# A change to a kernel

A Trainium2 kernel in Tile. Each change is traced through the code before it is run; then its result is given, and at the end why.

## The inputs

From the reference program:

~~~python
kernel_name = 'mk_pixart_seq_d1_seqx_r4_8f379d'
~~~

The reference program's inputs, by name, type and shape:

~~~text
x: float32 [8, 512, 256]
cond_1024: float32 [8, 256]
ctx_1024: float32 [8, 64, 256]
L0_xcond_ln_gamma: float32 [256]
L0_xcond_ln_beta: float32 [256]
L0_xcond_Wq: float32 [256, 256]
L0_xcond_Wk: float32 [256, 256]
L0_xcond_Wv: float32 [256, 256]
L0_xcond_router_W: float32 [768, 3]
L0_xcond_router_b: float32 [3]
L0_xcond_e_w1: float32 [3, 768, 512]
L0_xcond_e_b1: float32 [3, 512]
L0_xcond_e_w2: float32 [3, 512, 256]
L0_xcond_e_b2: float32 [3, 256]
L0_xcond_gate_w1: float32 [768, 256]
L0_xcond_gate_b1: float32 [256]
L0_xcond_gate_w2: float32 [256, 256]
L0_xcond_gate_b2: float32 [256]
L0_xcond_out_w: float32 [256, 256]
L0_xcond_out_b: float32 [256]
~~~

## The kernel

This version passes the check below. Parts that the changes do not touch are left out, as marked.

~~~python
from contextlib import ExitStack
import concourse.bass as bass
import concourse.tile as tile
from concourse import mybir
from concourse.masks import make_identity
from concourse._compat import with_exitstack
F32 = mybir.dt.float32
AF = mybir.ActivationFunctionType
ALU = mybir.AluOpType
AX = mybir.AxisListType
PSUM = bass.MemoryType.PSUM
@with_exitstack
def kernel_body(
    ctx: ExitStack,
    tc: tile.TileContext,
    x: bass.AP,
    cond: bass.AP,
    context: bass.AP,
    ln_gamma: bass.AP,
    ln_beta: bass.AP,
    Wq: bass.AP,
    Wk: bass.AP,
# ... lines 23 to 36 left out
):
    nc = tc.nc
    P = 128
    B, T, H = x.shape
    CT = context.shape[1]
    E, C3, RH = e_w1.shape
    KH = H // P
    NT = T // P
    RC = RH // P
    NE = E * RC
    NCH = NE + H // P
    G0 = E * RH
    R0 = G0 + H
    ED = E - 1
    NP = B // 2
    LN_EPS = 1e-5
    SCALE = float(H) ** -0.5
    const = ctx.enter_context(tc.tile_pool(name="const", bufs=1))
    dram = ctx.enter_context(tc.tile_pool(name="dram", bufs=2, space=bass.MemoryType.DRAM))
    setup = ctx.enter_context(tc.tile_pool(name="setup", bufs=2))
    xpool = ctx.enter_context(tc.tile_pool(name="xpool", bufs=2))
    npool = ctx.enter_context(tc.tile_pool(name="npool", bufs=2))
    work = ctx.enter_context(tc.tile_pool(name="work", bufs=2))
    hpool = ctx.enter_context(tc.tile_pool(name="hpool", bufs=1))
    psum = ctx.enter_context(tc.tile_pool(name="psum", bufs=1, space=PSUM))
    spare = []
    bank_of = {}
    def bank(i, name):
        ps = psum.tile([P, 512], F32, tag=f"b{i}", name=name)
        bank_of[ps.name] = i
        return ps
    def spares(*banks):
        spare[:] = banks
    def misc(name):
        spare.append(spare.pop(0))
        return bank(spare[-1], name)
    spares(4, 6, 7)
    def h_tile(i, g, name):
        return hpool.tile([P, RC, T], F32, tag=f"h{i}{g}", name=name)
    ident = const.tile([P, P], F32, tag="ident", name="ident")
    make_identity(nc, ident)
    eps_t = const.tile([P, 1], F32, tag="eps_t", name="eps_t")
    warm_t = const.tile([P, 1], F32, tag="warm_t", name="warm_t")
    def load_table(func):
        nc.scalar.activation(warm_t, warm_t, func)
    x_sb = {}
    TB = 32
    NH = T // 2
    NJ = NH // TB
    SIDES = [(i, h) for i in range(2) for h in range(2)]
    def side(i, h):
        q = (2 * i + h) * TB
        return slice(q, q + TB)
    def tile_rows(rows, a, h):
        lo = h * NH + a * P
        return rows[lo : lo + P, :].rearrange("(j r) d -> r j d", r=TB)
    def load_x(b):
        x_sb[b] = xpool.tile([P, NT, H], F32, tag="x", name=f"x_{b}")
        j, a = b // 2, b % 2
        if j == 0:
            rows = x[b].rearrange("(t p) d -> p t d", p=P)
            for ts in [slice(t, t + 1) for t in range(NT)] if a == 0 else [slice(0, NT)]:
                nc.sync.dma_start(x_sb[b][:, ts, :], rows[:, ts, :])
            return
        for i, h in SIDES:
            nc.sync.dma_start(x_sb[b][side(i, h), :, :], tile_rows(x[2 * j + i], a, h))
    def load_x_blocks(b):
        S["xb", b] = xpool.tile([P, KH, T], F32, tag="xb", name=f"xb_{b}")
        load_blocks(S["xb", b], x[b])
    def rows_of(w):
        return w.rearrange("(k p) n -> p k n", p=P)
    def pairs_of(w):
        return w.rearrange("(p k) n -> p k n", p=P)
    NX = B * CT // P
    HK = KH * RH
    def scratch(i, g, name):
        return h_tile(i, g, name).rearrange("p r t -> p (r t)")
    def by_k(flat, n):
        return flat.rearrange("p (k n) -> p k n", n=n)
# ... lines 116 to 126 left out
    NL = 2 * P + H
# ... lines 128 to 137 left out
    NR = NE + 5 * KH + E * KH
    anchor = slice(2 * H, 3 * H)
    rb_c = const.tile([ED, 2], F32, tag="rb_c", name="rb_c")
# ... lines 141 to 156 left out
    def load_router():
        rb_rows = router_b.rearrange("(e o) -> e o", o=1)
        nc.gpsimd.dma_start(rw, rows_of(router_W))
        nc.gpsimd.dma_start(rb_c[:, 0:1], rb_rows[1:, :])
        nc.gpsimd.dma_start(rb_c[:, 1:], rb_rows[0:1, :].to_broadcast([ED, 1]))
    rwd = const.tile([P, 3 * KH, ED], F32, tag="rwd", name="rwd")
    w1 = const.tile([P, 2 * KH, R0 + ED], F32, tag="w1", name="w1")
    ws = const.tile([P, 3, R0 // (2 * P), P], F32, tag="ws", name="ws")
    S1, S2, S4 = range(3)
    def load_first(g):
        src, n = (e_w1[g], RH) if g < E else (gate_w1, H)
        cs = slice(g * RH, g * RH + n)
        nc.sync.dma_start(w1[:, KH:, cs], rows_of(src[H : 2 * H, :]))
        nc.sync.dma_start(w1[:, :KH, cs], rows_of(src[:H, :]))
    def load_anchor(g):
        src = e_w1[g] if g < E else gate_w1
        nc.sync.dma_start(wa[g], rows_of(src[anchor, :]))
    def combine(a, sums, add):
        (a11, a12), (a21, a22) = a
        s1, s2, s4 = sums
        add(s1, a21, a22, ALU.add)
        add(s2, s1, a11, ALU.subtract)
        add(a21, a11, a21, ALU.subtract)
        add(s4, a12, s2, ALU.subtract)
    def combine_gate():
        combine(
            [[gw2_sb[:, k, i * P : (i + 1) * P] for k in range(2)] for i in range(2)],
            [gw2s[:, s, :] for s in (S1, S2, S4)],
            nc.gpsimd.tensor_tensor,
        )
    def combine_weights(g):
        n = RH if g < E else H
        qs = slice(g * RH // (2 * P), (g * RH + n) // (2 * P))
        a = w1[:, :KH, g * RH : g * RH + n].rearrange("p k (q i c) -> p k q i c", i=2, c=P)
        combine(
            [[a[:, k, :, i, :] for k in range(2)] for i in range(2)],
            [ws[:, s, qs, :] for s in (S1, S2, S4)],
            nc.gpsimd.tensor_tensor,
        )
    cols = const.tile([P, NR], F32, tag="cols", name="cols")
# ... lines 197 to 202 left out
    QB = 32
    condT = const.tile([P, KH, QB], F32, tag="condT", name="condT")
    nc.gpsimd.memset(condT, 0.0)
    vT = const.tile([P, KH, B * CT], F32, tag="vT", name="vT")
    mr = const.tile([P, KH, B, CT], F32, tag="mr", name="mr")
    nc.gpsimd.memset(rw2, 0.0)
    def router_weights():
        nc.gpsimd.tensor_tensor(
            rwd, rw[:, :, 1:], rw[:, :, 0:1].to_broadcast([P, 3 * KH, ED]), ALU.subtract
        )
        nc.gpsimd.tensor_copy(w1[:, KH:, R0:], rwd[:, KH : 2 * KH, :])
        for m in range(KH):
            nc.gpsimd.tensor_copy(mr[:, m, :, 0], rwd[:, m, 0:1].to_broadcast([P, B]))
        nc.gpsimd.tensor_copy(rw2[:, :, 1], rwd[:, :KH, 1])
        nc.gpsimd.tensor_tensor(rb_c[:, 0:1], rb_c[:, 0:1], rb_c[:, 1:], ALU.subtract)
    gg = const.tile([P, H], F32, tag="gg", name="gg")
    turn = [0]
    def either(name):
        turn[0] += 1
        return bank((1, 2, 0, 3)[turn[0] % 4], name)
    ps_wake = []
    def wake(n):
        if not ps_wake:
            ps_wake.append(misc("ps_wake"))
        zeros = nc.const_aps.tensor(0.0, [P, P], F32)
        for _ in range(n):
            nc.tensor.matmul(ps_wake[0][:, :P], zeros, zeros, start=True, stop=True)
    def small_transposes():
        pt = either("pt_rows")
        nc.tensor.transpose(pt[:, :P], rows, ident)
        nc.vector.tensor_copy(cols, pt[:, :NR])
        nc.gpsimd.tensor_copy(b2T[:, :, :E], b2_c.rearrange("p e k -> p k e"))
        nc.vector.tensor_copy(
            condT[:, :, :B], pt[:, NR : NR + KH * B].rearrange("p (b k) -> p k b", k=KH)
        )
    def context_transposes(d):
        pt = either(f"pt_ctx_{d}").rearrange("p (k b t q) -> p k b t q", k=KH, b=B, t=NX // 2)
        for k in range(KH):
            for t in range(NX // 2):
                nc.tensor.transpose(
                    pt[:, k, :, t, :], ctx_sb[:, d * (NX // 2) + t, k : H : KH], ident
                )
        dst = ctxT.rearrange("p k (b h c) -> p (k b) h c", b=B, h=2)[:, :, d, :]
        src = pt.rearrange("p k b t q -> p (k b) (t q)")
        (nc.scalar.copy if d else nc.vector.tensor_copy)(dst, src)
    def transpose_weights(dst, w_sb, name, evacuate, in_order=False):
        pt = either(f"pt_{name}")
# ... lines 250 to 260 left out
    def project(w_sb, src, evacuate, name, ms=range(KH), parts=1):
        def part(t, h):
            return t.rearrange("p (b h c) -> p b h c", b=B, h=parts)[:, :, h, :]
        for m in ms:
            ps = either(f"ps_{name}_{m}")
            for h in range(parts):
                for k in range(KH):
                    nc.tensor.matmul(
                        part(ps, h), w_sb[:, k, m * P : (m + 1) * P], part(src[:, k, :], h),
                        start=(k == 0 and h == 0), stop=(k == KH - 1), skip_group_check=h > 0,
                    )
            evacuate(m, ps)
    def keep_v(m, ps):
        nc.scalar.copy(vT[:, m, :], ps)
    def join_keys():
        ps = either("ps_kq").rearrange("p (m n) -> p m n", n=H)
        for m in range(KH):
            for k in range(KH):
                nc.tensor.matmul(
                    ps[:, m, :], wkT[:, k, m * P : (m + 1) * P], wqT[:, k, :],
                    start=(k == 0), stop=(k == KH - 1),
                )
        nc.scalar.copy(wkqT, ps)
    def keep_m(m, ps):
        ps = ps.rearrange("p (b c) -> p b c", c=CT)
        first = m0[:, m * B : (m + 1) * B]
        nc.scalar.copy(first, ps[:, :, 0])
        nc.vector.tensor_tensor(
            mr[:, m, :, 1:], ps[:, :, 1:], first.unsqueeze(2).to_broadcast([P, B, CT - 1]), ALU.subtract
        )
    rbias = const.tile([P, NP, ED], F32, tag="rbias", name="rbias")
    def row_half(i):
        return slice(i * CT, (i + 1) * CT)
    rbd = dram.tile([2, NP, ED], F32, tag="rbd", name="rbd")
# ... lines 295 to 308 left out
    def store_router_anchor():
        nc.gpsimd.dma_start(rbd.rearrange("i j e -> e (i j)"), rrow)
    def load_router_column():
        nc.gpsimd.dma_start(
            rw_all.rearrange("p d e -> p (d e)"),
            router_W[:H, :].rearrange("d e -> (d e)").partition_broadcast(P),
        )
        nc.gpsimd.dma_start(gamma_all, ln_gamma.partition_broadcast(P))
    def router_column():
        nc.gpsimd.tensor_tensor(gg, rw_all[:, :, ED], rw_all[:, :, 0], ALU.subtract)
        nc.gpsimd.tensor_tensor(gg, gg, gamma_all, ALU.mult)
    def spread_router_bias():
        for i in range(2):
            nc.gpsimd.dma_start(
                rbias[row_half(i), :, :].rearrange("p j e -> p (j e)"),
                rbd[i].rearrange("j e -> (j e)").partition_broadcast(CT),
            )
    def store_router_rows(j):
        S["vrd", j] = dram.tile([2, ED, CT], F32, tag="vrd", name=f"vrd_{j}")
        for i in range(2):
            nc.gpsimd.dma_start(
                S["vrd", j][i].rearrange("e c -> c e"), S["vw", j][row_half(i), R0:]
            )
    def spread_router_rows(j):
        vrd = S.pop(("vrd", j))
        S["vr", j] = work.tile([P, ED, 2, TB], F32, tag="vr", name=f"vr_{j}", bufs=1)
        for i in range(2):
            nc.gpsimd.dma_start(
                S["vr", j][row_half(i), :, :, :].rearrange("p e g c -> p (e g c)"),
                vrd[i].rearrange("e c -> (e c)").partition_broadcast(CT),
            )
    abias = const.tile([P, NCH, B], F32, tag="abias", name="abias")
    ar = {}
    def anchor_rows(g):
        n = RC if g < E else KH
        ps = (either if g == E else misc)(f"ps_ar_{g}")[:, : n * QB]
        for k in range(KH):
            w = wa[g][:, k, :].rearrange("p (c i f) -> p i c f", i=P // QB, f=QB)
            for i in range(P // QB):
                nc.tensor.matmul(
                    ps[i * QB : (i + 1) * QB, :].rearrange("p (c f) -> p c f", f=QB),
                    condT[:, k, :], w[:, i, :, :], start=(k == 0), stop=(k == KH - 1),
                )
        ar[g] = setup.tile([P, n * QB], F32, tag="ar", name=f"ar_{g}")
        nc.vector.transpose(ar[g], ps)
    def anchor_columns(g):
        n = RC if g < E else KH
        cs = slice(g * RC, g * RC + n)
        nc.vector.tensor_tensor(
            abias[:, cs, :],
            ar[g].rearrange("p (c b) -> p c b", b=QB)[:, :, :B],
            b1_c[:, cs].unsqueeze(2).to_broadcast([P, n, B]),
            ALU.add,
        )
    w2o = const.tile([P, NE, H], F32, tag="w2o", name="w2o")
    w2s = const.tile([P, 3, NE // 2, P], F32, tag="w2s", name="w2s")
    b2o = const.tile([P, KH, E], F32, tag="b2o", name="b2o")
    b2T = const.tile([P, KH, QB], F32, tag="b2T", name="b2T")
    nc.gpsimd.memset(b2T, 0.0)
    ow_sb = const.tile([P, KH, H], F32, tag="ow_sb", name="ow_sb")
    gw2_sb = const.tile([P, KH, H], F32, tag="gw2_sb", name="gw2_sb")
    gw2s = const.tile([P, 3, P], F32, tag="gw2s", name="gw2s")
    w2 = {}
    def load_blocks(dst, src):
        for k in range(dst.shape[1]):
            for i in range(P // TB):
                lo = k * P + i * TB
                nc.sync.dma_start(
                    dst[i * TB : (i + 1) * TB, k, :].rearrange("r (j c) -> r j c", c=TB),
                    src[:, lo : lo + TB].rearrange("(j r) c -> r j c", r=TB),
                )
    def late_scratch():
        scr = scratch(1, 1, "scr_wa")
        wa[1], wa[2] = by_k(scr[:, :HK], RH), by_k(scr[:, HK:], RH)
        scr = scratch(0, 2, "scr_w2")
        w2[0], w2[1] = by_k(scr[:, :HK], RH), by_k(scr[:, HK:], RH)
        scr = scratch(1, 2, "scr_w2T")
        w2[2], w2["T"] = by_k(scr[:, :HK], RH), by_k(scr[:, HK:], RH)
    def load_second(e):
        load_blocks(w2[e], e_w2[e])
    def transpose_second(e):
        for k in range(KH):
            nc.vector.transpose(w2["T"][:, k, :], w2[e][:, k, :])
    def second_layer(e):
        w2T = w2["T"]
        for i in range(0, RC, 2):
            ps = misc(f"ps_w2o_{e}_{i}")
            for d in range(2):
                for k in range(KH):
                    nc.tensor.matmul(
                        ps[:, d * H : (d + 1) * H], w2T[:, k, (i + d) * P : (i + d + 1) * P], ow_sb[:, k, :],
                        start=(k == 0), stop=(k == KH - 1),
                    )
            c = e * RC + i
            nc.scalar.copy(w2o[:, c : c + 2, :].rearrange("p c n -> p (c n)"), ps)
    def combine_second(e):
        a = w2o[:, e * RC : (e + 1) * RC, :].rearrange("p (q k) (i c) -> p q k i c", k=2, i=2)
        combine(
            [[a[:, :, k, i, :] for k in range(2)] for i in range(2)],
            [w2s[:, s, e * RC // 2 : (e + 1) * RC // 2, :] for s in (S1, S2, S4)],
            nc.gpsimd.tensor_tensor,
        )
    def second_bias():
# ... lines 412 to 419 left out
        blocks = setup.tile([P, KH * QB], F32, tag="ar", name="b2b")
# ... lines 421 to 427 left out
    S = {}
    unsummed = []
    def aggregate(most=0):
        while len(unsummed) > most:
            nc.vector.bn_aggr(*unsummed.pop(0))
    def statistics(b, t0, t1):
        j, i = b // 2, b % 2
        if b % 2 == 0 and t0 == 0:
            S["mv", j] = work.tile([P, 2, NT, nc.vector.BN_AGGR_DIM], F32, tag="mv", name=f"mv_{j}")
        for t in range(t0, t1):
            st = work.tile([P, nc.vector.BN_STATS_DIM], F32, tag="st", name=f"st_{b}_{t}")
            nc.vector.bn_stats(st, x_sb[b][:, t, :])
            unsummed.append((S["mv", j][:, i, t, :], st))
            aggregate(1)
    def deviation(b):
        aggregate()
        j, i = b // 2, b % 2
        S["sd", b] = work.tile([P, NT], F32, tag="sd", name=f"sd_{b}")
        nc.scalar.activation(S["sd", b], S["mv", j][:, i, :, 1], AF.Sqrt, bias=eps_t)
    def normalize(b, t0=0, t1=NT):
        mv = S["mv", b // 2][:, b % 2]
        if t0 == 0:
            S["rstd", b] = work.tile([P, NT], F32, tag="rstd", name=f"rstd_{b}")
            nc.vector.reciprocal(S["rstd", b], S["sd", b])
        rstd = S["rstd", b]
        xn = x_sb[b]
        for t in range(t0, t1):
            nc.vector.tensor_scalar(
                xn[:, t, :], x_sb[b][:, t, :], mv[:, t, 0:1], rstd[:, t : t + 1], ALU.subtract, ALU.mult
            )
        S["xn", b] = xn
    def scale_x(dst, k, src, vector):
        if vector:
            nc.vector.tensor_scalar(
                dst, src, gamma_c[:, k : k + 1], beta_c[:, k : k + 1], ALU.mult, ALU.add
            )
        else:
            nc.scalar.activation(
                dst, src, AF.Identity, bias=beta_c[:, k : k + 1], scale=gamma_c[:, k : k + 1]
            )
    def transpose_x(b, banks):
        S["nxT", b] = npool.tile([P, KH, T], F32, tag="nxT", name=f"nxT_{b}")
        for k in range(KH):
            pt = banks[k](f"pt_x_{b}_{k}")
            for t in range(NT):
                nc.tensor.transpose(
                    pt[:, t * P : (t + 1) * P], S["xn", b][:, t, k * P : (k + 1) * P], ident
                )
            scale_x(S["nxT", b][:, k, :], k, pt, b > k)
    def logits(j):
        if ("lg", j) not in S:
            S["lg", j] = work.tile([P, E, NJ], F32, tag="lg", name=f"lg_{j}")
            nc.gpsimd.memset(S["lg", j][:, 0, :], 0.0)
        return S["lg", j]
    def router_part(b, t0=0, t1=NT):
        j, a = b // 2, b % 2
        lg = logits(j)
        junk = work.tile([P, H], F32, tag="pv", name=f"junk_{b}", bufs=1)
        sums = lg[:, 2, a * NT : (a + 1) * NT]
        if j == 0:
            sums = work.tile([P, NT], F32, tag="ls", name=f"ls_{b}")
# ... lines 489 to 498 left out
    def store_x(b):
        j, a = b // 2, b % 2
        if a == 0:
            S["xd", j] = dram.tile([2, T, H], F32, tag="xd", name=f"xd_{j}")
        for i, h in SIDES:
            nc.sync.dma_start(tile_rows(S["xd", j][i], a, h), S["xn", b][side(i, h), :, :])
    def regroup_x(b):
        xg = work.tile([P, KH, T], F32, tag="xg", name=f"xg_{b}", bufs=1)
        load_blocks(xg, S["xd", b // 2][b % 2])
        S["xg", b] = xg
    def transpose_blocks(b):
        xg = S.pop(("xg", b))
        nxT = npool.tile([P, KH, T], F32, tag="nxT", name=f"nxT_{b}")
        S["nxT", b] = nxT
        for k in range(KH):
            nc.vector.transpose(nxT[:, k, :], xg[:, k, :])
            scale_x(nxT[:, k, :], k, nxT[:, k, :], False)
    def combine_x(j, engine, ts=range(4)):
        b11, b21, b12, b22 = (S["nxT", 2 * j + i][:, k, :] for i in range(2) for k in range(KH))
        if 0 in ts:
            S["T", j] = work.tile([P, 3, T], F32, tag="T", name=f"T_{j}", bufs=1)
        t1, t2, t4 = (S["T", j][:, i, :] for i in range(3))
        t3 = b12
        for i, (dst, p, q) in enumerate(((t1, b12, b11), (t2, b22, t1), (t3, b22, b12), (t4, b21, t2))):
            if i in ts:
                engine.tensor_tensor(dst, p, q, ALU.subtract)
    def scores(j):
# ... lines 526 to 536 left out
        w = work.tile([P, 2, NJ, TB], F32, tag="w", name=f"w_{j}", bufs=1)
# ... lines 538 to 542 left out
        mx = work.tile([P, NJ], F32, tag="mx", name=f"mx_{j}")
        nc.vector.tensor_reduce(mx, tokens, AX.XY, ALU.max)
        sm = work.tile([P, NJ], F32, tag="sm", name=f"sm_{j}")
# ... lines 546 to 550 left out
        nmx = work.tile([P, NJ], F32, tag="nmx", name=f"nmx_{j}")
# ... lines 552 to 557 left out
    def sum_weights(j):
        nc.vector.tensor_reduce(
            S["sm", j], S["w", j].rearrange("p g j c -> p j g c"), AX.XY, ALU.add
        )
    def by_token(a):
        return a.unsqueeze(1).unsqueeze(3).to_broadcast([P, 2, NJ, TB])
    def softmax(j):
        w, sm = S["w", j], S.pop(("sm", j))
        rs = work.tile([P, NJ], F32, tag="rs", name=f"rs_{j}")
        nc.vector.reciprocal(rs, sm)
        nc.vector.tensor_tensor(w, w, by_token(rs), ALU.mult)
    def turn_weights(j):
        wT, w = work.tile([P, T], F32, tag="wT", name=f"wT_{j}", bufs=1), S["w", j]
        S["wT", j] = wT
        nc.vector.transpose(wT, w.rearrange("p g j c -> p (g j c)"))
        for i, h in SIDES:
            nc.vector.transpose(
                wT[side(i, 1 - h), h * NH : (h + 1) * NH],
                w[side(i, h), 1 - h, :, :].rearrange("p j c -> p (j c)"),
            )
    def router_logits(j):
        w, lg, vr = S["w", j], S["lg", j], S["vr", j]
        le = work.tile([P, ED, NJ], F32, tag="le", name=f"le_{j}")
        for e in range(ED):
            pv = work.tile([P, 2, NJ, TB], F32, tag="pv", name=f"pv_{j}_{e}", bufs=1)
# ... lines 583 to 592 left out
        mx = work.tile([P, NJ], F32, tag="rmx", name=f"rmx_{j}")
# ... lines 594 to 597 left out
    def router_exp(j):
        S["ex", j] = work.tile([P, E, NJ], F32, tag="ex", name=f"ex_{j}")
        nc.scalar.activation(S["ex", j], S.pop(("lg", j)), AF.Exp)
    pr = const.tile([P, TB], F32, tag="pr", name="pr")
    nc.gpsimd.memset(pr, 0.0)
    def router(j):
        ex = S.pop(("ex", j))
        sm = work.tile([P, NJ], F32, tag="rsm", name=f"rsm_{j}")
        nc.vector.tensor_reduce(sm, ex.rearrange("p e j -> p j e"), AX.X, ALU.add)
        rs = work.tile([P, NJ], F32, tag="rrs", name=f"rrs_{j}")
        nc.vector.reciprocal(rs, sm)
        nc.vector.tensor_tensor(
            pr[:, : E * NJ].rearrange("p (e j) -> p e j", j=NJ),
            ex, rs.unsqueeze(1).to_broadcast([P, E, NJ]), ALU.mult,
        )
    def spread_probabilities(j):
        n = E * NJ
        prT = work.tile([P, TB], F32, tag="prT", name=f"prT_{j}", bufs=1)
        nc.vector.transpose(prT, pr)
        pd = dram.tile([len(SIDES), E * NH], F32, tag="pd", name=f"pd_{j}")
# ... lines 618 to 621 left out
        S["pb", j] = work.tile([P, 2, 2, E, NH], F32, tag="pb", name=f"pb_{j}", bufs=1)
# ... lines 623 to 625 left out
    def by_side(flat):
        return flat.rearrange("p (h t) -> p h t", h=2)
    def value_weights(j, g, copy=nc.scalar.copy, whole=True):
        if ("vw", j) not in S:
            S["vw", j] = work.tile([P, R0 + ED], F32, tag="vw", name=f"vw_{j}", bufs=1)
# ... lines 631 to 633 left out
        for k in range(KH):
# ... lines 635 to 640 left out
            )
        copy(vw, ps)
        if whole and g < E:
            value_differences(j, g)
    def values(j, c=0):
        return S["vw", j] if j < 2 or c >= NE else w1[:, KH + j - 2, :]
    def value_differences(j, g):
        odd = values(j)[CT:, g * RH : (g + 1) * RH]
        odd = odd.rearrange("p (q i c) -> p q i c", i=2, c=P)
        nc.vector.tensor_tensor(odd[:, :, 0, :], odd[:, :, 0, :], odd[:, :, 1, :], ALU.subtract)
    V = {}
    def values_together(e, point):
        def add(dst, a, b):
            nc.gpsimd.tensor_tensor(dst, a, b, ALU.add)
        def sub(dst, a, b):
            nc.gpsimd.tensor_tensor(dst, a, b, ALU.subtract)
        def load(name, k, g):
            nc.sync.dma_start(V[name], e_w1[g][H + k * P : H + (k + 1) * P, :])
        def added(name, k, g):
            nc.gpsimd.dma_start(V[name], e_w1[g][H + k * P : H + (k + 1) * P, :], accum_op=ALU.add)
        def summed(dst, src):
            nc.gpsimd.dma_start(dst, src, accum_op=ALU.add)
        def v(j, k):
            return vT[:, k, j * P : (j + 1) * P]
        def w(k, g):
            return w1[:, KH + k, g * RH : (g + 1) * RH]
        def out(g):
            return S["vw", 1][:, g * RH : (g + 1) * RH]
        def home(tag, *names):
            t = work.tile([P, T], F32, tag=tag, name=f"v_{names[0]}", bufs=2 if tag == "yb" else 1)
            n = len(names)
            for m, name in enumerate(names):
                V[name] = t[:, m * (T // n) : (m + 1) * (T // n)]
            return t
        def pair_of(pool, shape, tag, *names):
            t = pool.tile(shape, F32, tag=tag, name=f"v_{names[0]}").rearrange("p a b -> p (a b)")
            V[names[0]], V[names[1]] = t[:, :T], t[:, T:]
        def multiply(c, lhsT, rhs, n=None):
            if n is not None:
                V[c] = bank(n, f"ps_v{c}")
            product(V[c], lhsT, rhs, start=n is not None)
        def single(c, lhsT, rhs, dst):
            ps = misc(f"ps_v{c}")
            product(ps, lhsT, rhs, start=True)
            nc.scalar.copy(dst, ps)
        def read(c, dst, sign=1):
            if sign > 0:
                nc.scalar.copy(dst, V[c])
            else:
                nc.scalar.mul(dst, V[c], -1.0)
        def vector(dst, c, op):
            nc.vector.tensor_tensor(dst, dst, V[c], op)
        at = e, point
        if at == (0, "A"):
            home("yb", "F1")
            home("r21", "G1")
            load("F1", 1, 0)
            load("G1", 0, 0)
        elif at == (0, "B"):
            added("F1", 1, 1)
        elif at == (1, "S"):
            home("r11", "F3")
            pairs = home("w", "a9", "a1", "a11", "a7").rearrange("p (n c) -> p n c", c=P)
            home("yb", "na4", "na2", "a5", "a3")
            pair_of(xpool, [P, KH, T], "xb", "t5", "t21")
            pair_of(xpool, [P, KH, T], "xb", "t6", "t22")
            home("r12", "t1")
            home("r22", "t31")
            nc.scalar.copy(V["F3"], V["F1"])
            added("F3", 0, 0)
            added("G1", 1, 0)
            every = vT[:, :, P:].rearrange("p k (n c) -> p k n c", c=P)
            add(V["a5"], v(1, 1), v(2, 1))
            sub(pairs[:, :3, :], every[:, 0, :, :], every[:, 1, :, :])
            sub(V["na4"], v(2, 1), v(3, 1))
            sub(V["na2"], V["na4"], v(2, 0))
            sub(V["a3"], V["a1"], V["a11"])
            add(V["a11"], V["a9"], V["a11"])
            add(V["a7"], v(1, 1), v(2, 0))
        elif at == (1, "A"):
            spares(7)
            single("c6", V["a5"], w(1, 2), V["t6"])
        elif at == (1, "B"):
            spares(7, 4, 6)
            multiply("c1", v(3, 1), w(1, 1), 5)
            read("c1", w(1, 1))
        elif at == (1, "C"):
            pair_of(xpool, [P, NT, H], "x", "F5", "Fb")
            pair_of(xpool, [P, NT, H], "x", "G3", "G2")
            load("G2", 1, 0)
            load("G3", 0, 0)
            multiply("c1", V["na2"], V["F3"])
            read("c1", V["t21"], -1)
            single("c5", V["na4"], V["G1"], V["t5"])
            added("F3", 0, 1)
            added("G2", 1, 2)
            added("G3", 0, 2)
        elif at == (1, "D"):
            multiply("c1", V["a1"], V["F1"])
            read("c1", V["t1"], -1)
            t = home("pv", "na8", "na6", "nv2", "na10").rearrange("p (n c) -> p n c", c=P)
            ahead = vT[:, 0, 2 * P :].rearrange("p (n c) -> p n c", c=P)
            nc.scalar.mul(t[:, 2:, :], ahead, -1.0)
            sub(t[:, :2, :], t[:, 2:, :], v(1, 0).unsqueeze(1).to_broadcast([P, 2, P]))
            sub(V["na10"], V["na10"], V["a9"])
        elif at == (1, "D late"):
            multiply("c1", V["a3"], w(0, 0))
            read("c1", w(1, 0), -1)
        elif at == (1, "E"):
            nc.scalar.copy(V["Fb"], V["G2"])
            added("Fb", 0, 0)
            summed(V["t1"], V["t5"])
            summed(V["t21"], V["t5"])
            added("G3", 0, 1)
        elif at == (2, "A"):
            nc.scalar.copy(V["F5"], V["F3"])
            added("F5", 0, 2)
            added("Fb", 0, 2)
        elif at == (2, "C"):
            nc.sync.dma_start(w(0, 0), V["t1"])
            multiply("c3", V["nv2"], V["F3"], 6)
            read("c3", V["t31"])
            summed(V["t21"], V["t31"])
        elif at == (2, "D"):
            multiply("c3", V["a7"], V["F5"])
            read("c3", V["t22"])
            added("F5", 1, 2)
            summed(V["t22"], V["t6"])
        elif at == (2, "E"):
            S["vw", 1] = work.tile([P, R0 + ED], F32, tag="vw", name="vw_1", bufs=1)
            V["G5"] = work.tile([P, 3, T], F32, tag="T", name="v_G5", bufs=1)[:, 0, :]
            multiply("c3", V["na8"], w(0, 2))
            read("c3", out(0))
            read("c3", out(2), -1)
        elif at == (E, "begin"):
            spares(4)
            nc.scalar.copy(V["G5"], V["Fb"])
            added("G5", 0, 1)
            multiply("c4", v(3, 0), w(0, 1), 7)
            vector(w(1, 1), "c4", ALU.add)
            nc.scalar.mul(w(0, 1), V["t21"], -1.0)
        elif at == (E, "P1"):
            multiply("c2", v(1, 1), V["F5"], 6)
            vector(out(2), "c2", ALU.add)
            read("c2", w(0, 2), -1)
            summed(w(0, 2), V["t22"])
        elif at == (E, "P5"):
            multiply("c2", V["na6"], V["Fb"])
            read("c2", out(1))
            multiply("c4", V["na10"], V["G5"])
            vector(out(0), "c2", ALU.subtract)
            vector(out(1), "c4", ALU.subtract)
        elif at == (E, "P6"):
            spares(4, 6)
            multiply("c4", V["a9"], V["G3"])
            vector(out(0), "c4", ALU.add)
        elif at == (E, "P2"):
            multiply("c4", V["a11"], V["G2"])
            nc.vector.tensor_tensor(w(1, 2), w(1, 0), V["c4"], ALU.add)
            nc.scalar.mul(w(1, 2), w(1, 2), -1.0)
    GROUPS = (NE // 2, *range(NE // 2))
    PAIRS = [(1 + 2 * e, 2 + 2 * e) for e in range(E)]
    Z_BANKS = ((5, 7), (0, 2), (5, 7))
    U, Z, Y = {}, {}, {}
    last_half, finished = {}, {}
    def product(ps, lhsT, rhs, start=False):
        return nc.tensor.matmul(ps, lhsT, rhs, start=start, stop=True, skip_group_check=not start)
    def half_product(ps, lhsT, rhs, half, start=False):
        prior_half, prior = last_half.get(ps.name, (half, None))
        if prior_half == half or start:
            ins = product(ps, lhsT, rhs, start)
        else:
            tag = bank_of[ps.name]
            if tag not in finished:
                finished[tag] = [tc.alloc_semaphore(f"half_{tag}"), 0]
            finished[tag][1] += 1
            prior.then_inc(finished[tag][0])
            group = f"half_{tag}_{finished[tag][1]}"
            tc.add_to_no_dep_group(group, prior.ins)
            tc.no_tile_sem_insts.add(prior.ins.name)
            nc.tensor.wait_ge(*finished[tag])
            ins = product(ps, lhsT, rhs, start)
            tc.declare_fence(ins.ins, group=group)
        last_half[ps.name] = half, ins
    def read_bank(ps):
        last_half.pop(ps.name, None)
    def fresh(j, e):
        for n, y, z in zip(PAIRS[e], (4, 6), Z_BANKS[e]):
            Y[n], Z[n] = bank(y, f"ps_y_{j}_{n}"), bank(z, f"ps_z_{j}_{n}")
    def evidence(j, groups, W=None):
        todo = []
        for n, new in groups:
            c = 2 * GROUPS[n]
            for i, ps in ((0, Y[n] if new else U[n]), (1, Z[n])):
                todo.append((ps, i, c + (i if new else 1 - i), new))
        if W is not None:
            c = 2 * GROUPS[0]
            todo[:0] = [(Y[0], 0, c, False), (Z[0], 1, c, False)]
            todo[4:4] = [(U[0], 0, c + 1, False), (W, 1, c + 1, True)]
        for ps, i, c, start in todo:
            half = slice(i * CT, (i + 1) * CT)
            product(ps, values(j, c)[half, c * P : (c + 1) * P], S["wT", j][half, :], start=start)
    def chunk(n, i, d):
        if n == 0:
            return S["hg", i, d]
        c = 2 * GROUPS[n] + d
        return S["h", i, c // RC][:, c % RC, :]
    def silu(j, n, i, d, src=None):
        c = 2 * GROUPS[n] + d
        h = chunk(n, i, d)
        nc.scalar.activation(
            h, h if src is None else src, AF.Silu, bias=abias[:, c, 2 * j + i : 2 * j + i + 1]
        )
    def add(n, i, d, part):
        h = chunk(n, i, d)
        nc.vector.tensor_tensor(h, h, part, ALU.add)
    def keep_part(n, i, d, part):
        nc.scalar.copy(chunk(n, i, d), part)
    def hidden(j, q, k, i):
        return S["h", i, 2 * q // RC][:, (2 * q + k) % RC, :]
# ... lines 861 to 864 left out
        def a(k, d):
            return w1[:, k, (c + d) * P : (c + d + 1) * P]
# ... lines 867 to 876 left out
    def nx_product(j, n, which, start=False):
        product(*nx_operands(j, n, which), start=start)
    late = []
    def weigh_early(n):
        late.append((n, 0, 0))
    def weigh_rest(n):
        late.extend(((n, 1, 1), (n, 0, 1), (n, 1, 0), (n, None, None)))
    def weigh(j, most):
        for m, i, d in late[:most]:
            weigh_chunk(j, m, i, d)
        del late[:most]
    def weigh_chunk(j, m, i, d):
        q = GROUPS[m]
        if d is None:
            b12 = hidden(j, q, 0, 1)
            nc.vector.tensor_tensor(b12, b12, hidden(j, q, 0, 0), ALU.subtract)
        else:
            h = by_side(hidden(j, q, d, i))
            nc.vector.tensor_tensor(h, h, S["pb", j][:, i, :, 2 * q // RC, :], ALU.mult)
    def gate_layer(j, steps):
        n = 0
        for i in range(2):
            for k in range(KH):
                S["hg", i, k] = hpool.tile([P, T], F32, tag=f"hg{i}{k}", name=f"hg_{2 * j + i}_{k}")
        U[n], Z[n], Y[n] = (bank(i, f"ps_{u}_{j}_{n}") for i, u in ((0, "u"), (2, "z"), (3, "y")))
        nx_product(j, n, 1, True)
        keep_part(n, 0, 0, U[n])
        if j == 0:
            anchor_columns(E)
            anchor_columns(0)
        spares(7, 5)
        nx_product(j, n, 5, True)
        keep_part(n, 1, 1, Z[n])
        for step in steps.get("gate first", ()):
            step()
        nx_product(j, n, 2, True)
        nx_product(j, n, 6)
        keep_part(n, 1, 0, U[n])
        for step in steps.get("gate early", ()):
            step()
        nx_product(j, n, 3)
        for step in steps.get("gate", ()):
            step()
        nx_product(j, n, 7)
        add(n, 1, 1, U[n])
        for step in steps.get("gate end", ()):
            step()
        if j:
            return
        W = bank(1, f"ps_w_{j}")
        fresh(j, 0)
        evidence(j, [(m, True) for m in PAIRS[0]], W=W)
        add(n, 0, 0, Y[n])
        add(n, 1, 0, Z[n])
        add(n, 1, 1, W)
        silu(j, n, 0, 0)
    def finish_groups(j, groups):
        for n in groups:
            silu(j, n, 0, 1, U[n])
            if n:
                add(n, 1, 0, Z[n])
    def finish_odd(j, groups):
        for n in groups:
            silu(j, n, 1, 0)
    def expert_layer(j, e, steps):
        a, b = PAIRS[e]
        def run(point):
            for step in steps.get((e, point), ()):
                step()
        if e:
# ... lines 947 to 1007 left out
    SLOTS = (
        "Y.0 W.0 | vw",
        "P2.2 P5.2 | r a00.0",
        "P1.1 Z.1 | w11.0 s00.0 s11.0",
        "P4.0 Z.2 | st0.0",
        "U.0 P1.1 | st0.1 st0.2",
        "P5.2 Z.0 | k00.1 st0.3",
        "P1.2 P4.0 | k11.2 a10.0",
        "P2.3 P5.1 | st1.0 s10.0 st1.1 s01.0",
        "Y.2 P1.2 | st1.2",
        "P2.1 V.2 | st1.3 k00.2 g0 dev",
        "P6.1 P2.2 | g1",
        "P1.3 P3.2 | a00.2",
        "P6.2 P6.1 | g2 g3",
        "P3.2 P1.3 | k10.1 nm0.0",
        "Y.1 P5.3 | nm0.1 k00.3 nm0.2",
        "P5.1 Z.3 | nm0.3 xd0 s00.2 nm1.0 nm1.1",
        "Y.3 P6.2 | k11.1 nm1.2 nm1.3 xd1 xb0 xg xb1",
        "P7.1 P2.1 | w00.2 k10.2 lg0.0",
        "P5.3 P2.3 | a10.2",
        "P6.3 P7.1 | a00.1 s10.2 a00.3 k11.3",
        "P7.2 V.1 | a11.1 s00.1",
        "P1.4 P6.3 | w10.2 s00.3 w00.1",
        "Y.4 P7.2 | s11.1 w00.3 k10.3",
        "P1.6 P1.4 | a11.2",
        "U.1 P3.3 | w11.1 s11.2 lg0.1 k00.4",
        "P4.1 V.3 | w11.2",
        "U.2 P1.6 | lg0.2 lg0.3",
        "P4.2 P4.1 | lg1.0 k00.6 lg1.1",
        "P6.4 P3.1 | s01.1 lg1.2 lg1.3",
        "P7.3 P4.2 | w01.1",
        "P3.1 P6.4 | df.2 s01.2",
        "P6.6 P7.3 | w01.2 k10.4 a10.1",
        "P3.3 P5.6 | a11.3 s10.1",
        "P1.5 P6.6 | a10.3 s11.3 w10.1",
        "P7.4 Z.6 | s10.3 w11.3 k10.6",
        "P2.4 P1.5 | w10.3",
        "P4.3 P5.5 | df.1 k00.5 df.3",
        "U.3 P2.4 |",
        "P5.6 Z.5 | a00.4",
        "P6.5 P4.3 | s00.4 k11.6 w00.4",
        "P7.6 Z.4 | s01.3",
        "P5.5 P6.5 | w01.3",
        "P2.5 P7.6 | k10.5 k11.5",
        "Y.5 P3.6 | a11.6",
        "Y.6 P7.4 | s11.6 w11.6",
        "P7.5 P5.4 |",
        "P4.6 V.5 |",
        "P5.4 P7.5 |",
        "U.6 P3.5 | k11.4 a11.5",
        "P2.6 V.6 | a11.4 s11.5 s11.4 w11.5",
        "P3.5 P2.5 | w11.4",
        "P4.5 V.4 | a10.5",
        "U.5 P2.6 | a00.5 s10.5 s00.5",
        "U.4 P3.4 | w10.5 a00.6",
        "P4.4 P4.5 | w00.5 s00.6",
# ... lines 1064 to 1066 left out
    LATE = (
# ... lines 1068 to 1071 left out
    HOME = {
# ... lines 1073 to 1076 left out
    def half_layers(j):
        W = {}
        banks_of = {"U": U, "V": Z, "Y": Y, "Z": Z, "W": W}
        def target(kind, n):
            role = kind[0] if kind[0] != "P" else nx_role(kind)
            dst = banks_of[role]
            key = f"{'Z' if role == 'V' else role}.{n}"
            fresh_ = (n or role == "W") and (j, key) not in opened
            if fresh_:
                opened.add((j, key))
                dst[n] = bank(HOME[key], f"ps_{key[0].lower()}_{j}_{n}")
            return dst, fresh_
        def nx_role(kind):
            return {"2": "Y", "3": "Z", "5": "Z"}.get(kind[1], "U")
        def half(token, k):
            kind, n = token.split(".")
            n = int(n)
# ... lines 1094 to 1118 left out
        def step(token):
# ... lines 1120 to 1137 left out
            if kind[0] == "k":
                part = Z[n] if d and i else U[n]
                keep_part(n, i, d, part)
                read_bank(part)
            elif kind == "w11" and not n:
                add(n, 1, 1, W[0])
                read_bank(W[0])
            elif kind[0] == "w":
                weigh_chunk(j, n, i, d)
            elif kind[0] == "a":
                part = {(0, 0): Y, (1, 1): U, (1, 0): Z}[i, d][n]
                add(n, i, d, part)
                read_bank(part)
            elif kind == "s01":
                silu(j, n, 0, 1, U[n])
                read_bank(U[n])
# ... lines 1154 to 1159 left out
        for slot in SLOTS:
            products, steps = slot.split("|")
            for k, token in enumerate(products.split()):
                half(token, k)
            for token in steps.split():
                step(token)
        S["late", j] = [lambda t=tokens: [step(x) for x in t.split()] for tokens in LATE]
    gate_sums = {}
    def gate_differences(j, steps=range(4)):
        (b11, b12), (b21, b22) = [[S["hg", i, k] for i in range(2)] for k in range(2)]
        if 0 in steps:
            gate_sums[j] = [
                work.tile([P, T], F32, tag=tag, name=f"g_{name}_{j}", bufs=n)
                for name, tag, n in (("t2", "r21", 1), ("t3", "yb", 2), ("t4", "yb", 2))
            ]
        t2, t3, t4 = gate_sums[j]
        todo = ((b12, b12, b11), (t2, b22, b12), (t3, t2, b11), (t4, b21, t2))
        for n in steps:
            dst, p, m = todo[n]
            nc.vector.tensor_tensor(dst, p, m, ALU.subtract)
    def outputs(j, steps):
        last = j == NP - 1
        def run(point):
            for step in steps.get(point, ()):
                step()
        hg = [[S["hg", i, k] for i in range(2)] for k in range(2)]
        (b11, b12), (b21, b22) = hg
        gw = [[gw2_sb[:, k, i * P : (i + 1) * P] for k in range(2)] for i in range(2)]
        def scratch_x(tag):
            return work.tile([P, T], F32, tag=tag, name=f"g_{tag}_{j}", bufs=1)
        def gate(k, i, src, part=None):
            if part is not None:
                nc.vector.tensor_tensor(hg[k][i], src, part, ALU.add)
                src = hg[k][i]
            nc.scalar.activation(hg[k][i], src, AF.Sigmoid, bias=gb2_c[:, k : k + 1])
# ... lines 1195 to 1202 left out
        finish()
        nc.scalar.copy(g1, u)
        nc.scalar.copy(g22, z)
        spares(6, 7, 4)
        product(y, gw[0][1], b21, start=True)
        product(u, gw2s[:, S2, :], t2)
        nc.scalar.copy(g2, u)
        finish_silu()
        gate(0, 0, g1, y)
# ... lines 1212 to 1214 left out
        gate(1, 1, g22, u)
        run("begin")
        weigh_last()
        run("gate")
        NQ = NE // 2
        pb = S["pb", j]
        def a(q, i, k):
            return w2o[:, 2 * q + k, i * P : (i + 1) * P]
        def experts(ps, lhs, k, i, start=False, point=None):
            for q in range(NQ):
                if point is not None and q == NQ // 2:
                    run(point)
                product(ps, lhs(q), hidden(j, q, k, i), start=start and q == 0)
        def combo(s):
            return lambda q: w2s[:, s, q, :]
        def subtract(dst, other):
            (k, i), (k2, i2), (k3, i3) = dst, *other
            for e in range(E):
                d, p, m = (
                    S["h", ii, e].rearrange("p (q k) t -> p q k t", k=2)[:, :, kk, :]
                    for kk, ii in ((k, i), (k2, i2), (k3, i3))
                )
                nc.vector.tensor_tensor(d, p, m, ALU.subtract)
        def bias_sum(role, i, row):
            r = work.tile([P, T], F32, tag=role, name=f"{role}_{j}", bufs=1)
            nc.scalar.activation(
                by_side(r), pb[:, row, :, 1, :], AF.Identity, bias=b2o[:, i, 0:1],
                scale=b2o[:, i, 1:2],
            )
            for e in range(2, E):
                nc.vector.scalar_tensor_tensor(
                    by_side(r), pb[:, row, :, e, :], b2o[:, i, e : e + 1], by_side(r), ALU.mult, ALU.add
                )
            return r
        def keep(r, ps):
            nc.vector.tensor_tensor(r, r, ps, ALU.add)
        def store(yb, i, row, ts, queues):
            rows_out = out[2 * j + row, ts, :].rearrange("(j r) c -> r j c", r=TB)
            for m in range(P // TB):
                lo = i * P + m * TB
                queues[m % len(queues)].dma_start(
                    rows_out[:, :, lo : lo + TB],
                    yb[m * TB : (m + 1) * TB, ts].rearrange("r (j c) -> r j c", c=TB),
                )
        def finish(r, ps, i, row):
            yb = work.tile([P, T], F32, tag="yb", name=f"yb_{2 * j + row}_{i}")
            nc.vector.tensor_tensor(r, r, ps, ALU.add)
            nc.vector.tensor_tensor(r, r, S["hg", row, i], ALU.mult)
            nc.vector.transpose(yb, r)
            nc.gpsimd.tensor_tensor(yb, yb, S["xb", 2 * j + row][:, i, :], ALU.add)
            store(yb, i, row, slice(0, T), (nc.sync,))
        def finish_early(r, i, row):
            xb = S["xb", 2 * j + row][:, i, :]
            yb = work.tile([P, T], F32, tag="yb", name=f"yb_{2 * j + row}_{i}")
            nc.vector.transpose(yb, xb)
            nc.vector.tensor_tensor(r, r, S["hg", row, i], ALU.mult)
            nc.vector.tensor_tensor(r, r, yb, ALU.add)
        def gated(ps, i, row, ts):
            g = S["hg", row, i][:, ts]
            nc.vector.tensor_tensor(g, ps, g, ALU.mult)
            return g
        def finish_late(r, ps, i, row):
            g = gated(ps, i, row, slice(0, T))
            nc.vector.tensor_tensor(r, r, g, ALU.add)
            nc.vector.transpose(g, r)
            store(g, i, row, slice(0, T), (nc.sync,))
# ... lines 1281 to 1288 left out
        keep(r11, u)
        run("P1")
        experts(z, combo(S1), 0, 1, start=True)
        subtract((0, 1), ((1, 1), (0, 1)))
        keep(r22, z)
        subtract((0, 0), ((0, 1), (0, 0)))
        run("P5")
        experts(u, combo(S2), 0, 1)
        keep(r12, u)
        run("P6")
        if j + 1 < NP:
            experts(y, lambda q: a(q, 0, 1), 1, 0, start=True, point="P2 half")
            finish(r11, y, 0, 0)
            run("P2")
            subtract((0, 1), ((1, 0), (0, 1)))
            experts(u, lambda q: a(q, 1, 0), 0, 0)
# ... lines 1305 to 1313 left out
        def turn_rest(r):
            rest = work.tile([P, 2, NT, P], F32, tag="xg", name="rest", bufs=1)
            for n, part in enumerate((S["hg", 0, 0], r)):
                pt = misc(f"pt_rest_{n}")
                for t in range(NT):
                    ts = slice(t * P, (t + 1) * P)
                    nc.tensor.transpose(pt[:, ts], part[:, ts], ident)
                nc.scalar.copy(rest[:, n, :, :].rearrange("p t c -> p (t c)"), pt)
            return rest
        def token_experts(ps, t):
            for q in range(NQ):
                product(ps, hidden(j, q, 1, 0)[:, t * P : (t + 1) * P], a(q, 0, 1), start=q == 0)
        def finish_rows(y, rest, ps, t, queue):
            nc.vector.tensor_tensor(y, ps, rest[:, 0, t, :], ALU.mult)
            nc.vector.tensor_tensor(y, y, rest[:, 1, t, :], ALU.add)
            queue.dma_start(out[2 * j, t * P : (t + 1) * P, :P], y)
# ... lines 1330 to 1342 left out
        y = work.tile([P, NT, P], F32, tag="yb", name="y_rows")
        for t in range(NT):
            finish_rows(y[:, t, :], rest, tokens[t], t, nc.sync if t % 2 else nc.scalar)
    with tc.manual_schedule(engines=None):
# ... lines 1347 to 1351 left out
        for d in range(2):
            half = slice(d * NX // 2, (d + 1) * NX // 2)
            nc.sync.dma_start(ctx_sb[:, half, :], ctx_rows[:, half, :])
        nc.sync.dma_start(wv_sb, pairs_of(Wv))
        load_table(AF.Sqrt)
# ... lines 1357 to 1364 left out
        transpose_weights(wkT, wk_sb, "wk", nc.vector.tensor_copy)
        transpose_weights(wqT, wq_sb, "wq", nc.scalar.copy, True)
        wake(1)
        context_transposes(0)
# ... lines 1369 to 1408 left out
        for j in range(NP):
            within, between = {}, {}
            def put(where, n, step, *args):
                where.setdefault(n, []).append(lambda: step(*args))
            if j == 0:
                for e, points in enumerate(("AB", "SABCDE", "ACDE")):
                    for point in points:
                        put(within, (e, point), values_together, e, point)
                put(within, "gate first", value_weights, 0, 0, nc.scalar.copy, False)
                put(within, "gate early", value_differences, 0, 0)
                put(within, "gate early", value_weights, 0, 1, nc.scalar.copy, False)
                put(within, "gate", load_table, AF.Silu)
                put(within, (0, "S"), combine_x, 0, nc.vector, (3,))
# ... lines 1422 to 1445 left out
                put(within, (1, "B"), combine_second, 1)
                put(within, (1, "C"), transpose_second, 2)
                put(within, (1, "C"), anchor_columns, 2)
                put(within, (1, "D"), second_layer, 2)
                put(within, (1, "D"), combine_second, 2)
                put(within, (1, "D"), values_together, 1, "D late")
            if j == 0:
                put(within, (2, "A"), gate_differences, 0)
            if j + 1 < NP:
                b0, b1 = 2 * j + 2, 2 * j + 3
                if j + 2 < NP:
                    put(between, "begin" if j else "P7", load_x, b0 + 2)
                    put(between, "begin" if j else "P7", load_x, b1 + 2)
                if j == 0:
                    put(between, "P6", load_x_blocks, 0)
                    put(between, "P6", load_x_blocks, 1)
                if j == 0:
                    for b in (b0, b1):
                        put(within, (0, "D"), statistics, b, 0, NT)
                    for b in (b0, b1):
                        put(within, (1, "S"), deviation, b)
                    for b in (b0, b1):
                        put(within, (1, "S"), normalize, b)
                        put(within, (1, "S"), store_x, b)
                    put(within, (1, "C"), regroup_x, b0)
                    put(within, (1, "B"), router_part, b0)
                    put(within, (1, "B"), router_part, b1)
                put(between, "begin", transpose_blocks, b0)
                put(between, "gate", regroup_x, b1)
                put(between, "begin", value_weights, j + 1, E)
                put(between, "begin", store_router_rows, j + 1)
                put(between, "begin", spread_router_rows, j + 1)
                put(between, "P5", transpose_blocks, b1)
                put(between, "P2 half", scores, j + 1)
                put(between, "P2 half", combine_x, j + 1, nc.gpsimd)
                put(between, "P7", softmax, j + 1)
                put(between, "P7", turn_weights, j + 1)
                put(between, "P7", router_logits, j + 1)
                if j:
                    put(between, "P5", value_differences, j + 1, 0)
                    put(between, "P3", value_differences, j + 1, 2)
                else:
                    put(between, "P7", value_differences, 1, 0)
                    put(between, "P3", value_differences, 1, 2)
                put(between, "P3", router_exp, j + 1)
            if j == 0:
                for point in ("begin", "P1", "P5", "P6", "P2"):
                    put(between, point, values_together, E, point)
            gate_layer(j, within)
            if j:
                half_layers(j)
            else:
                for e in range(E):
                    expert_layer(j, e, within)
            outputs(j, between)
_INS = ["x", "cond_1024", "ctx_1024"] + [
    "L0_xcond_" + n
    for n in (
        "ln_gamma", "ln_beta", "Wq", "Wk", "Wv", "router_W", "router_b", "e_w1", "e_b1", "e_w2",
        "e_b2", "gate_w1", "gate_b1", "gate_w2", "gate_b2", "out_w", "out_b",
    )
]
_OUTS = [((8, 512, 256), "float32")]
def kernel(**inputs):
    import numpy as _np
    import concourse.bacc as _bacc
    import concourse.tile as _tile
    from concourse import mybir as _mybir
    from concourse.bass_utils import run_bass_kernel_spmd as _run
    nc = _bacc.Bacc("TRN2", target_bir_lowering=False, num_devices=1)
    arrays, args = {}, []
    for name in _INS:
        a = _np.ascontiguousarray(inputs[name])
        arrays[f"in_{name}_dram"] = a
        args.append(nc.dram_tensor(f"in_{name}_dram", a.shape, _mybir.dt.from_np(a.dtype), kind="ExternalInput").ap())
    for i, (shape, dtype) in enumerate(_OUTS):
        dt = _mybir.dt.from_np(_np.dtype(dtype))
        args.append(nc.dram_tensor(f"out_{i}_dram", shape, dt, kind="ExternalOutput").ap())
    with _tile.TileContext(nc) as tc:
        kernel_body(tc, *args)
    r = _run(nc, [arrays], core_ids=[0])
    got = tuple(r.results[0][f"out_{i}_dram"] for i in range(len(_OUTS)))
    return got[0]
~~~

## The check

Each version is built for the chip and then run in the instruction-level simulator with its race detector on. The run must end, and the outputs must be finite and agree with the reference within bounds. A version can fail by a data race, a semaphore race, a deadlock, NaN or inf, wrong values, a read of memory that it has not written, or a refusal by the build. The simulator fills memory that was never written with NaN and refuses most reads of bytes that still belong to an earlier tile. Tile gives a tile its slot at its first write; tiles of one tag take their slots in the order in which the code first writes them, while other ready work may be reordered; a deadlock over slots is found when the kernel is built.

## Change 1, to the kernel above

~~~diff
--- before.py
+++ after.py
@@ -706,11 +706,11 @@
             pair_of(xpool, [P, KH, T], "xb", "t6", "t22")
             home("r12", "t1")
             home("r22", "t31")
+            add(V["a5"], v(1, 1), v(2, 1))
             nc.scalar.copy(V["F3"], V["F1"])
             added("F3", 0, 0)
             added("G1", 1, 0)
             every = vT[:, :, P:].rearrange("p k (n c) -> p k n c", c=P)
-            add(V["a5"], v(1, 1), v(2, 1))
             sub(pairs[:, :3, :], every[:, 0, :, :], every[:, 1, :, :])
             sub(V["na4"], v(2, 1), v(3, 1))
             sub(V["na2"], V["na4"], v(2, 0))
@@ -771,10 +771,12 @@
             V["G5"] = work.tile([P, 3, T], F32, tag="T", name="v_G5", bufs=1)[:, 0, :]
             multiply("c3", V["na8"], w(0, 2))
             read("c3", out(0))
-            read("c3", out(2), -1)
         elif at == (E, "begin"):
             spares(4)
+            read("c3", out(2), -1)
             nc.scalar.copy(V["G5"], V["Fb"])
+            nc.scalar.copy(V["na8"], V["a9"])
+            nc.scalar.copy(V["nv2"], V["a11"])
             added("G5", 0, 1)
             multiply("c4", v(3, 0), w(0, 1), 7)
             vector(w(1, 1), "c4", ALU.add)
@@ -784,18 +786,18 @@
             vector(out(2), "c2", ALU.add)
             read("c2", w(0, 2), -1)
             summed(w(0, 2), V["t22"])
-        elif at == (E, "P5"):
+        elif at == (E, "P6"):
             multiply("c2", V["na6"], V["Fb"])
             read("c2", out(1))
             multiply("c4", V["na10"], V["G5"])
             vector(out(0), "c2", ALU.subtract)
             vector(out(1), "c4", ALU.subtract)
-        elif at == (E, "P6"):
             spares(4, 6)
-            multiply("c4", V["a9"], V["G3"])
+        elif at == (E, "P2 half"):
+            multiply("c4", V["na8"], V["G3"])
             vector(out(0), "c4", ALU.add)
         elif at == (E, "P2"):
-            multiply("c4", V["a11"], V["G2"])
+            multiply("c4", V["nv2"], V["G2"])
             nc.vector.tensor_tensor(w(1, 2), w(1, 0), V["c4"], ALU.add)
             nc.scalar.mul(w(1, 2), w(1, 2), -1.0)
     GROUPS = (NE // 2, *range(NE // 2))
@@ -1489,7 +1491,7 @@
                     put(between, "P3", value_differences, 1, 2)
                 put(between, "P3", router_exp, j + 1)
             if j == 0:
-                for point in ("begin", "P1", "P5", "P6", "P2"):
+                for point in ("begin", "P1", "P6", "P2 half", "P2"):
                     put(between, point, values_together, E, point)
             gate_layer(j, within)
             if j:
~~~

### Trace

1. Hunks in order.
 - (1,"S"): the GpSimd add into `V["a5"]` (tag yb) moves above the `F3` copy and two accumulating DMAs.
 - (2,"E"): `read("c3", out(2), -1)` leaves. It reads PSUM bank 6 (`ps_vc3`) and writes columns of `vw_1`.
 - (E,"begin"): that read lands after `spares(4)`. Two new ScalarE copies go a9→na8 and a11→nv2 (tag w to tag pv).
 - P5 body moves to P6: c2 (bank 6), c4 (bank 7), na6, na10, Fb, G5 (tag T). `spares(4, 6)` stays at P6.
 - The G3 product moves to "P2 half" and reads na8. The G2 product at P2 reads nv2.
 - The point list becomes begin, P1, P6, P2 half, P2.

2. a5 move. `v(1,1)` and `v(2,1)` are slices of `vT`, untouched by F3/G1. The a5 add was already ahead of the first write of the w home, so tag first-write order changes only across different tags (yb before r11). The F1 tile holds the other yb slot. Closed: operands are SBUF, legal for GpSimd.

3. New copies. a9 and a11 were made at (1,"S"): `sub(pairs[:, :3, :]...)`, then `add(V["a11"], V["a9"], V["a11"])`. na8's last read is `multiply("c3", V["na8"], w(0, 2))` at (2,"E"); nv2's is at (2,"C"); na10 took a9 at (1,"D"). All precede begin, so overwriting destroys nothing needed. Each is [128,128] fp32 SBUF.

4. Is pv still owned at P2? Printed pv users are junk in `router_part` (1,"B"), the home at (1,"D"), and `router_logits(1)` at "P7". P7 and P3 calls lie in omitted lines of `outputs`, after P2. `scores` is partly left out; its printed tiles are w, mx, sm, nmx. No printed line takes pv before P2.

5. Tag w: `scores(1)` at "P2 half" writes w_1 with bufs=1. Before, a11 was still read at P2, so w_1 waited; now the last w reads are at begin. This part loosens the schedule.

6. Arithmetic order. c4: v(3,0)·w(0,1), then na10·G5, then a9·G3, then a11·G2, same accumulation sequence. out(0): c3, minus c2, plus c4. out(1): c2 minus c4. out(2): −c3 at begin, plus c2 at P1. Sequence unchanged; `value_differences(1, 0)` is at P7, after out(0) is finished.

7. G5 on tag T: last read at P6, and `combine_x(1)` writes T_1 at "P2 half", later. G3/G2 on tag x: `load_x` comes at P7. c2 in bank 6 lives from P1 to P6; `spares(4)` holds until `spares(4, 6)` follows the c2 read. Those are consistent.

8. c3 in bank 6. Formerly its last read was in (2,"E"). Now it lives until the body of (E,"begin"). Who asks for bank 6 between? `outputs` executes `spares(6, 7, 4)` before `run("begin")`. From then `spare.append(spare.pop(0)); return bank(spare[-1], name)` gives bank 6 to the first `misc`, and the `spares(4)` protecting c3 comes only inside the values_together body.

9. Order inside "begin" for j=0: `transpose_blocks(2)`, `value_weights(1, E)`, `store_router_rows(1)`, `spread_router_rows(1)`, then `values_together(E, "begin")`, because its `put` loop stands last. So `value_weights(1, E)` runs under spares (6,7,4). It multiplies into a `ps` and ends with `copy(vw, ps)` on ScalarE. The line choosing its bank is left out. `either` would hand out 1, 2, 0 or 3, banks the gate layer uses; the spares calls ahead of value_weights at "gate first" and here fit `misc`, but that is inference.

10. If it is `misc`: ps is tag b6, bufs=1. Its first matmul waits for the release of ps_vc3, which needs the ScalarE read `read("c3", out(2), -1)`. That read is behind `copy(vw, ps)` in ScalarE's order, and the copy waits for the matmul. The body is under `tc.manual_schedule(engines=None)`, and ScalarE is strict FIFO by the Trainium skill's page on TensorE. PE → release → ACT read → ACT copy → PE closes a cycle. The w-tag stall of step 5 had no such cycle, since its awaited reader was a PE matmul free to proceed.

11. Could another route avoid it? An earlier `misc` in omitted lines 1212-1214 would take bank 6 itself, with a ScalarE or VectorE evacuation; a VectorE one could merely wait. With no `misc` before begin's values body, c3 stays intact and the version works.

12. Weighing: values, tags w/pv/T/x and c2/c4 hold. The riskiest access is the late bank-6 read of c3, behind a likely bank-6 request whose evacuation precedes it on the same engine. The expected first failure is a slot deadlock found when building; the unseen bank choice leaves the remaining doubt.

Verdict before the run: it deadlocks (chance of passing: 27 in 100).

### Result

The version deadlocked.

~~~text
DeadlockException: Deadlock detected!
Tile ps_vw_1_3_981 (needed by I-982, InstMatmult from kernel.py::635) is waiting for a slot of tag 'b6' of pool 'psum' (bufs=1); all of that tag's slots are held by ps_vc3_921.
Tile xb_0_1072 (needed by I-1073, InstDMACopy from kernel.py::376) is waiting for a slot of tag 'xb' of pool 'xpool' (bufs=2); all of that tag's slots are held by v_t5_688, v_t6_689.
If the tiles on a line above must be live at the same time, raise bufs= for their tag or give some of them another tag.
  line 1526, in kernel: with _tile.TileContext(nc) as tc:
~~~

## Trying a fix

Steps 9 and 10 found this: `ps_vw_1_3` is the 'b6' request and `ps_vc3` the holder, awaiting the moved `read("c3", out(2), -1)`. The 'xb' line follows: `xb_0` needs `t21` and `t22` reads queued behind. Restoring that read to (2, "E") frees bank 6 beforehand.

~~~diff
--- before.py
+++ after.py
@@ -772,7 +772,7 @@
             multiply("c3", V["na8"], w(0, 2))
             read("c3", out(0))
+            read("c3", out(2), -1)
         elif at == (E, "begin"):
             spares(4)
-            read("c3", out(2), -1)
             nc.scalar.copy(V["G5"], V["Fb"])
             nc.scalar.copy(V["na8"], V["a9"])
~~~

Both reads of c3 again precede the "begin" steps, so `value_weights(1, E)` finds bank 6 released, and the later reads of `t21` and `t22` can free tag xb. No tile or bank is added. The remaining doubt is the part the deadlock hid: `na8` and `nv2` must keep tag pv until P2, and left-out lines of `scores` or `outputs` could still matter. The printed tiles and orders suggest that they do not. Chance of passing: 88 in 100.

The patched version passed the check.

The run confirms that ending c3's life at `(2, "E")` lets both requests get their slots; it does not test the change's remaining hunks singly, and the patched version was not run on a chip. The patch cures the fault for the check, adding no order, but gives up the moved read. Another list in `spares(6, 7, 4)` might also serve, but none was run. In the try, "`t21` and `t22`" overstates: tag xb has `bufs=2`, so `xb_0` alone needs one slot.

## Why change 1 failed

A tag with one slot stays with its tile until that tile's last use, so no request for the slot may have to be served before that use can run. The rule comes from `bufs=1` on the psum pool and from the message. Before the change, the last two of c3's four reads stood at `(2, "E")`, ahead of `spares(6, 7, 4)`, so the bank had no reader left when it was offered again.

On a chip. The build stops while the instructions are being ordered, so no program exists and nothing reaches a chip.

The trace in hindsight. The verdict was right. Steps 8 to 10 decided it, and they hold.

Steps 9 to 11 rested on left-out lines: whether the bank came from `misc`, and whether an omitted `misc` came first. The message settles the first waiter, and the patched version's pass bears out the cycle. Step 11's way out by a VectorE evacuation was none under the order of step 10: the matmuls of `value_weights(1, E)` would stand behind the blocked one on PE, and their ScalarE copy still ahead of the moved read. The trace did not foresee the `xb` wait, which went with the first. The patched version also bears out what steps 4 to 7 concluded about tags pv, w, T and x.

To carry over. When the last use of a tile in a one-slot tag is moved later, list every request for that slot that now comes before it, and check whether the moved use has to wait for that request's work, through data or through the order of any engine.
